# A change to a kernel

A Trainium2 kernel in raw Bass. Each change is traced through the code before it is run; then its result is given, and at the end why.

## The inputs

From the reference program:

~~~python
kernel_name = 'mk_gnn_resnorm_d4_gnn_r8_89de73'
~~~

The reference program's inputs, by name, type and shape:

~~~text
x: float32 [12500, 64]
src: int32 [200000]
dst: int32 [200000]
edge_type_33: int32 [200000]
edge_weight1: float32 [200000, 1]
L0_gnn_relation_emb: float32 [32, 64]
L1_gnn_msg_W: float32 [2, 64, 129]
L1_gnn_msg_b: float32 [2, 64]
L1_gnn_gru_Wih: float32 [2, 192, 64]
L1_gnn_gru_bih: float32 [2, 192]
L1_gnn_gru_Whh: float32 [2, 192, 64]
L1_gnn_gru_bhh: float32 [2, 192]
L2_gnn_W1_l: float32 [64, 16]
L2_gnn_b1: float32 [16]
L2_gnn_W1_r: float32 [64, 16]
L2_gnn_W2_l: float32 [16, 64]
L2_gnn_b2: float32 [64]
L2_gnn_W2_r: float32 [16, 64]
L3_gnn_W1_l: float32 [128, 64]
L3_gnn_b1: float32 [128]
L3_gnn_W1_r: float32 [128, 64]
L3_gnn_W2_l: float32 [64, 128]
L3_gnn_b2: float32 [64]
L3_gnn_W2_r: float32 [64, 128]
~~~

## The kernel

This version passes the check below. Parts that the changes do not touch are left out, as marked.

~~~python
import concourse.bass as bass
from concourse import mybir
from contextlib import ExitStack
FP32 = mybir.dt.float32
BF16 = mybir.dt.bfloat16
I32 = mybir.dt.int32
I16 = mybir.dt.int16
ALU = mybir.AluOpType
ACT = mybir.ActivationFunctionType
AX = mybir.AxisListType
P = 128
D = 64
N = 12500
NB = -(-N // P)
LAST = N - (NB - 1) * P
E = 200000
EP, EC = 125, E // 125
R = 32
G = 32
QG = G // 4
GROUPS = 52
TILES = GROUPS * G
assert TILES >= E // P + NB and GROUPS % 2 == 0
ITERS = GROUPS // 2
W = D + 2
TW = 100
C_EE, C_NE, C_A, C_PP = 96, 97, 98, 99
RW = D + 2
CH = 5
HC = 40
NCH = HC // CH
GITERS = EC // HC // 2
KB = 7
NITERS = NB // KB
assert NITERS * KB == NB
MIN_NORM = 1e-15
MAX_NORM = 1.0 - 0.004
# ... lines 38 to 44 stand in the diff
    with ctx:
        def sb(name, shape, dt=FP32):
            return ctx.enter_context(nc.sbuf_tensor(name, shape, dt))
        def sem(name):
            return ctx.enter_context(nc.semaphore(name))
        payload = [nc.dram_tensor(f"payload_{k}", (TILES * P, 4), I32, kind="Internal").ap() for k in ("src", "dst")]
        block_rows = [nc.dram_tensor(f"block_rows_{k}", (2, TILES), I16, kind="Internal").ap() for k in ("src", "dst")]
        table_hyp = nc.dram_tensor("table_hyp", (NB * P, TW), FP32, kind="Internal").ap()
        table_lin = nc.dram_tensor("table_lin", (NB * P, D), FP32, kind="Internal").ap()
        xs = sb("xs", [P, NB, D])
        acc = sb("acc", [P, NB, W])
        tab = sb("tab", [P, NB, TW])
        rows = sb("rows", [P, 2, G, TW])
        onehot = sb("onehot", [P, 2, G, P])
        head0 = sb("head0", [P, G, TW])
        rel0 = sb("rel0", [P, G, RW])
        msg = sb("msg", [P, G, W])
        type_hot = sb("type_hot", [P, 2, G, R])
        sel_t = sb("sel_t", [P, 2, 4 * P])
        type_t = sb("type_t", [P, 2, P])
        pay = sb("pay", [P, 2, G, 4], I32)
        sc = sb("sc", [P, SLOTS, G])
        rowoff = sb("rowoff", [1, 2, TILES], I16)
# ... lines 68 to 70 left out
        ident = sb("ident", [P, P])
        iota_bf = sb("iota_bf", [P, NB], BF16)
        before = sb("before", [P, P], BF16)
        notbefore = sb("notbefore", [P, P], BF16)
        ones_bf = sb("ones_bf", [P, P], BF16)
# ... lines 76 to 78 left out
        head = [head0[:, :, :], flat_x[:, 0:G * TW].rearrange("p (t c) -> p t c", c=TW)]
        rel = [rel0[:, :, :], flat_x[:, G * TW:G * (TW + RW)].rearrange("p (t c) -> p t c", c=RW)]
        flat_rel = rel0[:, :, :].rearrange("p t c -> p (t c)")
        w_c1 = flat_rel[:, 0:2 * P].rearrange("p (l c) -> p l c", l=2)
        w_c2 = flat_rel[:, 2 * P:4 * P].rearrange("p (l c) -> p l c", l=2)
        w_cnt = flat_rel[0:D + 3, 6 * P:7 * P].rearrange("p (t c) -> p t c", t=2)
        b_c1 = flat_rel[:, 4 * P:4 * P + 2]
        b_c2 = flat_rel[:, 5 * P:6 * P].rearrange("p (l c) -> p l c", l=2)
        flat_head = head0[:, :, :].rearrange("p t c -> p (t c)")
        w_msg = flat_head[:, 0:2 * D].rearrange("p (t d) -> p t d", t=2)
        w_ih = flat_head[0:D + 1, 2 * D:8 * D].rearrange("p (t d) -> p t d", t=2)
        w_hh = flat_head[0:D + 1, 8 * D:14 * D].rearrange("p (t d) -> p t d", t=2)
        flat_rows = rows[:, :, :, :].rearrange("p a b c -> p (a b c)")
        big = flat_rows[:, 0:NB * D].rearrange("p (b d) -> p b d", d=D)
        y = tab[:, :, :].rearrange("p a b -> p (a b)")[:, 0:NB * D].rearrange("p (b d) -> p b d", d=D)
        flat_hot = onehot[:, :, :, :].rearrange("p a b c -> p (a b c)")
        hist = flat_hot.bitcast(BF16)[0:EP, 0:2 * HC * NB].rearrange("p (h c b) -> p h c b", h=2, b=NB)
# ... lines 96 to 102 stand in the diff
        picked = flat_rows[0:EP, 2500:2500 + CH * NB].rearrange("p (c b) -> p c b", b=NB)
        start_f = flat_rows[:, 3000:3000 + CH * NB].rearrange("p (c b) -> p c b", b=NB)
        count_f = flat_rows[:, 3500:3500 + CH * NB].rearrange("p (c b) -> p c b", b=NB)
        bucket = flat_rows[:, 4000:4000 + 6 * NB].rearrange("p (k b) -> p k b", b=NB)
        bucket_i = flat_rows.bitcast(I32)[:, 4600:4600 + 2 * NB].rearrange("p (k b) -> p k b", b=NB)
        TPP = TILES // P
        tile_no = flat_rows[:, 4800:4800 + TPP]
        tile_blk = flat_rows[:, 4820:4820 + TPP]
        tile_off = flat_rows.bitcast(I16)[:, 2 * 4840:2 * 4840 + 2 * TPP].rearrange("p (k t) -> p k t", k=2)
# ... lines 112 to 124 stand in the diff
        tick = {k: sem(f"tick_{k}") for k in ("sp", "pool", "dve", "act", "pe")}
        arrived = sem("arrived")
        loads = sem("loads")
        stores = sem("stores")
        cleared = sem("cleared")
        x_again = sem("x_again")
        S = {}
        for k in range(2):
            for n in ("hist_counted", "start_ready", "ranked", "rank_read", "staged", "hot_ready"):
                S[n, k] = sem(f"{n}_{k}")
            S["sent", k] = [sem(f"sent_{k}_{h}") for h in range(2)]
            for n in ("norms_asked", "norms_done", "q_staged", "q_transposed", "q_copied", "q_made", "q_kept"):
                S[n, k] = sem(f"{n}_{k}")
# ... lines 138 to 145 left out
        for n in range(4):
            for m in ("blk_staged", "blk_transposed", "blk_copied", "blk_mid", "blk_mid_kept", "blk_made", "blk_act", "blk_act2", "blk_back"):
# ... lines 148 to 150 left out
        def over(v, w):
            return v.unsqueeze(2).to_broadcast([v.shape[0], v.shape[1], w])
# ... lines 153 to 155 left out
        def await_reg(eng, who, s, v):
            eng.wait_ge(s, v)
            eng.sem_inc(tick[who], 1)
        pv = [p.rearrange("(g q t) k -> g q t k", q=P, t=G) for p in payload]
# ... lines 160 to 174 left out
        def _(sp):
# ... lines 176 to 180 left out
            for t, name in ((iota, "iota"), (ident, "ident")):
# ... lines 182 to 192 left out
            with sp.Fori(0, GROUPS) as g:
                for k in range(2):
                    sp.dma_start(pv[k][bass.ds(g, 1)].rearrange("a q t k -> (a q) t k"), fill).then_inc(stores, 16)
# ... lines 196 to 206 left out
            def load_rowoff(k):
                nonlocal n
                sp.dma_start(rowoff[0:1, :, :].rearrange("p k t -> p (k t)"),
                             block_rows[k].rearrange("k t -> (k t)").unsqueeze(0)).then_inc(loads, 16)
                n += 1
                sp.wait_ge(loads, n * 16)
            def run_pass(m, k):
                with sp.Fori(0, ITERS) as i:
                    for h in range(2):
                        await_reg(sp, "sp", S["rows_free", m], 2 * i + (h + 1))
                        sp.dma_start(pay[:, h, :, :],
                                     pv[k][bass.ds(2 * i + h, 1)].rearrange("a q t k -> (a q) t k")).then_inc(S["loaded", m][h], 16)
# ... lines 219 to 227 left out
            sp.wait_ge(S["q_kept", 0], NITERS)
# ... lines 229 to 231 left out
            sp.wait_ge(S["q_kept", 1], NITERS)
# ... lines 233 to 243 left out
                sp.dma_start(w_ih[D:D + 1, t, :], a["L1_gnn_gru_bih"][t:t + 1, :]).then_inc(x_again, 16)
                sp.dma_start(w_hh[0:D, t, :], a["WhhT"][t]).then_inc(x_again, 16)
                sp.dma_start(w_hh[D:D + 1, t, :], a["L1_gnn_gru_bhh"][t:t + 1, :]).then_inc(x_again, 16)
            for l, (h, names) in enumerate(((16, ("L2_gnn_W1_l", "L2_gnn_W1_r", "L2_gnn_W2_l", "L2_gnn_W2_r", "L2_b1c")),
                                            (128, ("L3_W1_lT", "L3_W1_rT", "L3_W2_lT", "L3_W2_rT", "L3_b1c")))):
                sp.dma_start(w_c1[0:D, l, 0:h], a[names[0]]).then_inc(x_again, 16)
                sp.dma_start(w_c1[D:P, l, 0:h], a[names[1]]).then_inc(x_again, 16)
                sp.dma_start(w_c2[0:h, l, 0:D], a[names[2]]).then_inc(x_again, 16)
                sp.dma_start(w_c2[0:h, l, D:P], a[names[3]]).then_inc(x_again, 16)
                sp.dma_start(b_c1[0:h, l:l + 1], a[names[4]]).then_inc(x_again, 16)
            sp.dma_start(b_c2[:, 0, :], a["L2_gnn_b2"].partition_broadcast(P)).then_inc(x_again, 16)
            sp.dma_start(b_c2[:, 1, :], a["L3_gnn_b2"].partition_broadcast(P)).then_inc(x_again, 16)
            meet(sp, BN["hop1"])
# ... lines 257 to 267 stand in the diff
            for l in range(2):
                run_pass(4 + 2 * l, 1)
                sp.wait_ge(S["blk_back", 12 + l], NITERS)
                store_table(table_lin, big)
                meet(sp, BN[f"c{l}a"])
                run_pass(5 + 2 * l, 1)
                if l == 0:
                    sp.wait_ge(S["blk_back", 12], NITERS + 1)
                    store_table(table_lin, xs[:, :, :])
                    meet(sp, BN["c0b"])
                else:
                    sp.wait_ge(S["blk_back", 13], NITERS + 1)
                    sp.dma_start(out[0:(NB - 1) * P, :].rearrange("(b p) d -> p b d", p=P), xs[:, 0:NB - 1, :]).then_inc(stores, 16)
# ... lines 281 to 285 left out
        def _(pool):
            meet(pool, B_CONST)
            for k in range(2):
                sent = S["sent", k]
                with pool.Fori(0, GITERS) as i:
                    for h in range(2):
                        await_reg(pool, "pool", S["staged", k], 2 * i + (h + 1))
                        for c in range(HC):
                            pool.indirect_dma_start(
                                out=payload[k][:, :], out_offset=bass.IndirectOffsetOnAxis(ap=addr[:, h, c:c + 1], axis=0),
                                in_=stage[:, h, c, :], in_offset=None).then_inc(sent[h], 16)
                for h in range(2):
                    pool.wait_ge(sent[h], GITERS * HC * 16)
# ... lines 299 to 301 left out
            def gather(m, i, h):
                table, width = (table_hyp, TW) if m < 2 else (table_lin, D)
                await_reg(pool, "pool", S["loaded", m][h], 16 * i + 16)
                await_reg(pool, "pool", S["rows_free", m], 2 * i + (h + 1))
                for t in range(G):
                    pool.indirect_dma_start(
                        out=rows[:, h, t, 0:width], out_offset=None, in_=table[:, :],
                        in_offset=bass.IndirectOffsetOnAxis(ap=pay[:, h, t, 0:1], axis=0)).then_inc(S["gathered", m][h], 16)
            def mix(m, g, h):
                hd, rl = head[h][:, :, 0:D], rel[h][:, :, 0:D]
                await_reg(pool, "pool", S["coefficients", m], g + 1)
                nc.gpsimd.tensor_tensor(rl, rl, over(EO[:, 3, :], D), ALU.mult).then_inc(S["mixed", m], 1)
# ... lines 314 to 316 left out
            def run_pass(m):
                if m < 2:
                    gather(m, 0, 0)
                    gather(m, 0, 1)
                    with pool.Fori(0, ITERS - 1) as i:
# ... lines 322 to 326 left out
                else:
                    with pool.Fori(0, ITERS) as i:
                        for h in range(2):
                            gather(m, i, h)
                for h in range(2):
                    pool.wait_ge(S["gathered", m][h], ITERS * G * 16)
# ... lines 333 to 337 left out
            meet(pool, BN["tab2"])
            run_pass(2)
            meet(pool, BN["gru0"])
            run_pass(3)
            meet(pool, BN["gru1"])
            for l in range(2):
                run_pass(4 + 2 * l)
                meet(pool, BN[f"c{l}a"])
                run_pass(5 + 2 * l)
                meet(pool, BN[f"c{l}b"])
        @block.tensor
        def _(pe):
# ... lines 350 to 370 stand in the diff
                                 start=True, stop=False, skip_group_check=True)
                with pe.Fori(0, GITERS) as i:
                    for h in range(2):
                        await_reg(pe, "pe", S["hot_ready", k], 2 * i + (h + 1 + 2 * GITERS))
                        for c in range(NCH):
                            hot_c = hist[:, h, c * CH:c * CH + CH, :].rearrange("p c b -> p (c b)")
                            nc.tensor.matmul(place[0:EP, 0:CH * NB], before[0:EP, 0:EP], hot_c,
                                             start=False, stop=False, skip_group_check=True).then_inc(S["ranked", k], 1)
                            await_reg(pe, "pe", S["rank_read", k], (2 * i + h) * NCH + (c + 1))
                            nc.tensor.matmul(place[0:EP, 0:CH * NB], notbefore[0:EP, 0:EP], hot_c,
                                             start=False, stop=False, skip_group_check=True)
                meet(pe, B_G[k])
            meet(pe, BN["x"])
            def make_q(k):
                with pe.Fori(0, NITERS) as i:
                    await_reg(pe, "pe", S["q_staged", k], i + 1)
                    for j in range(KB):
                        last = nc.tensor.transpose(bank[j // 4][0:D, (j % 4) * P:(j % 4) * P + P], st_u[:, j, 0:D], ident[:, :])
                    last.then_inc(S["q_transposed", k], 1)
                    await_reg(pe, "pe", S["q_copied", k], i + 1)
                    for j in range(KB):
                        last = nc.tensor.matmul(bank[2][:, j * R:j * R + R], st_uT[0:D, j, :], relT[:, :], start=True, stop=True)
                    last.then_inc(S["q_made", k], 1)
            regs = [pe.alloc_register(f"head_block_{j}") for j in range(4)]
            def turn(m, g, h, q):
                await_reg(pe, "pe", S["fetch_copied", m], g * QG + (q + 1))
                for j in range(4):
                    nc.tensor.transpose(ps_sel[q % 2][:, j * P:j * P + P], onehot[:, h, 4 * q + j, :], ident[:, :])
                nc.tensor.transpose(ps_rel[q % 2][:, 0:P], type_hot[:, h, 4 * q:4 * q + 4, :].rearrange("p a b -> p (a b)"),
                                    ident[:, :]).then_inc(S["transposed", m], 1)
            def fetch(m, g, h, q):
                pe.load(regs, rowoff[0:1, 1, bass.ds(g * G + 4 * q, 4)])
                await_reg(pe, "pe", S["sel_copied", m], g * QG + (q + 1))
                for j in range(4):
                    b = pe.snap(regs[j], min_val=0, max_val=(NB - 1) * TW)
                    nc.tensor.matmul(ps_head[q % 2][:, j * TW:j * TW + TW], sel_t[:, q % 2, j * P:j * P + P],
                                     flat_tab[:, bass.ds(b, TW)], start=True, stop=True)
# ... lines 408 to 417 left out
            def sum_group(m, g, h):
# ... lines 419 to 421 left out
                for q in range(QG):
                    await_reg(pe, "pe", S["accumulated", m], g * QG + (q + 1))
                    for j in range(4):
                        t = 4 * q + j
                        mv = head[h][:, t, 0:W] if hyp else rows[:, h, t, 0:W]
                        last = nc.tensor.matmul(ps_sum[q % 2][:, j * W:j * W + W], onehot[:, h, t, :], mv, start=True, stop=True)
                    last.then_inc(S["scattered", m], 1)
            def run_pass(m):
                if m < 2:
                    fetch_group(m, 0, 0)
                    with pe.Fori(0, ITERS - 1) as i:
                        fetch_group(m, 2 * i + 1, 1)
                        sum_group(m, 2 * i, 0)
                        fetch_group(m, 2 * i + 2, 0)
                        sum_group(m, 2 * i + 1, 1)
                    fetch_group(m, GROUPS - 1, 1)
                    sum_group(m, GROUPS - 2, 0)
                    sum_group(m, GROUPS - 1, 1)
                else:
                    with pe.Fori(0, ITERS) as i:
                        for h in range(2):
                            await_reg(pe, "pe", S["hot_made", m], 2 * i + (h + 1))
                            await_reg(pe, "pe", S["gathered", m][h], (i + 1) * (G * 16))
                            sum_group(m, 2 * i + h, h)
# ... lines 446 to 472 stand in the diff
                    await_reg(pe, "pe", S["blk_staged", s], i + 1)
                    for j in range(KB):
                        last = nc.tensor.transpose(bank[j // 4][:, (j % 4) * P:(j % 4) * P + P], st_u[:, j, :], ident[:, :])
                    last.then_inc(S["blk_transposed", s], 1)
                    await_reg(pe, "pe", S["blk_copied", s], i + 1)
                    for j in range(KB):
                        last = nc.tensor.matmul(bank[2 + j // 4][:, (j % 4) * P:(j % 4) * P + P], w_c1[:, l, :], st_uT[:, j, :],
                                                start=True, stop=True)
                    last.then_inc(S["blk_mid", s], 1)
                    await_reg(pe, "pe", S["blk_mid_kept", s], i + 1)
                    for j in range(KB):
                        last = nc.tensor.matmul(bank[4 + j // 4][:, (j % 4) * P:(j % 4) * P + P], st_hT[:, j, :], w_c2[:, l, :],
                                                start=True, stop=True)
                    last.then_inc(S["blk_made", s], 1)
# ... lines 487 to 507 left out
        def _(act):
# ... lines 509 to 519 left out
            def make_q(k):
                with act.Fori(0, NITERS) as i:
                    await_reg(act, "act", S["q_transposed", k], i + 1)
                    nc.scalar.copy(st_uT[0:D, 0:4, :], bank[0][0:D, :].rearrange("p (b c) -> p b c", c=P))
                    nc.scalar.copy(st_uT[0:D, 4:KB, :], bank[1][0:D, 0:(KB - 4) * P].rearrange("p (b c) -> p b c", c=P)
                                   ).then_inc(S["q_copied", k], 1)
            def run_pass(m):
# ... lines 527 to 529 left out
                act.sem_inc(S["fetch_copied", m], 2)
# ... lines 531 to 550 left out
                def group(g, h, ahead):
                    answer(g, h, 1, T1, T1, ACT.Tanh)
                    for _ in range(AHEAD[0]):
                        next(ahead, None)
                    answer(g, h, 2, U1, U2, ACT.Sqrt)
                    for _ in range(AHEAD[1]):
# ... lines 557 to 565 left out
                with act.Fori(0, ITERS - 1) as i:
# ... lines 567 to 580 left out
            make_q(1)
            meet(act, BN["hop0"])
            run_pass(1)
            root(1, 3)
            root(1, 4)
            meet(act, BN["hop1"])
            meet(act, BN["tab2"])
            def copy_turned(s, both):
                nc.scalar.copy(st_uT[:, 0:4, :], bank[0][:, :].rearrange("p (b c) -> p b c", c=P))
                last = nc.scalar.copy(st_uT[:, 4:KB, :], bank[1][:, 0:(KB - 4) * P].rearrange("p (b c) -> p b c", c=P))
                if both:
                    nc.scalar.copy(st_xT[0:D + 3, 0:4, :], bank[2][0:D + 3, :].rearrange("p (b c) -> p b c", c=P))
                    last = nc.scalar.copy(st_xT[0:D + 3, 4:KB, :], bank[3][0:D + 3, 0:(KB - 4) * P].rearrange("p (b c) -> p b c", c=P))
# ... lines 594 to 615 stand in the diff
            def conv(l):
                s = 12 + l
                with act.Fori(0, NITERS) as i:
                    await_reg(act, "act", S["blk_transposed", s], i + 1)
                    copy_turned(s, False)
                    await_reg(act, "act", S["blk_mid", s], i + 1)
                    nc.scalar.activation(st_hT[:, 0:4, :], bank[2][:, :].rearrange("p (b c) -> p b c", c=P), ACT.Relu, bias=b_c1[:, l:l + 1])
                    nc.scalar.activation(st_hT[:, 4:KB, :], bank[3][:, 0:(KB - 4) * P].rearrange("p (b c) -> p b c", c=P), ACT.Relu,
                                         bias=b_c1[:, l:l + 1]).then_inc(S["blk_mid_kept", s], 1)
            run_pass(2)
            gru(0)
            meet(act, BN["gru0"])
            run_pass(3)
            gru(1)
            meet(act, BN["gru1"])
            for l in range(2):
# ... lines 632 to 635 left out
                act.wait_ge(S["blk_act2", 12 + l], 1)
                nc.scalar.activation(stat[:, 1, :], stat[:, 0, :], ACT.Sqrt).then_inc(S["blk_act", 12 + l], 1)
                meet(act, BN[f"c{l}b"])
        @block.vector
        def _(dve):
            V = nc.vector
            def tt(o, x, y_, op, last=True):
                r = V.tensor_tensor(o, x, y_, op)
                if last:
# ... lines 645 to 670 left out
            V.memset(ones_bf[:, :], 1.0)
            dve.drain()
            meet(dve, B_CONST)
            V.tensor_copy(iota_bf[:, :], iota[:, 0:NB])
            tt(start_f.rearrange("p c b -> p (c b)")[:, 0:P], ident[:, :], iota[:, :], ALU.mult)
# ... lines 676 to 678 left out
            V.tensor_scalar(bucket[:, 0, 0:1], stat[:, 0, 0:1], float(TPP), None, ALU.mult)
            TY = keyf
# ... lines 681 to 683 left out
            ty0 = hist[:, 0, :, :].rearrange("p c b -> p (c b)")[:, 0:EC]
            ts(ty0, TY, 0.0, ALU.is_equal)
            stt(TY, ty0, float(R), TY, ALU.mult, ALU.add)
            V.tensor_copy(edges_in[:, 2, :], TY)
            V.tensor_copy(stat[:, 5, 0:TPP], tile_no)
            dve.drain()
            def make_hist(h, c0):
                V.tensor_tensor(hist[:, h, :, :], over(keyf[:, bass.ds(c0, HC)], NB),
                                iota_bf[0:EP, :].unsqueeze(1).to_broadcast([EP, HC, NB]), ALU.is_equal)
            for k in range(2):
                key = edges_in[:, k, :]
                tmpi = flat_rows.bitcast(I32)[0:EP, 2500:2500 + EC]
                V.tensor_scalar(tmpi, key, 7, None, ALU.arith_shift_right)
# ... lines 697 to 708 stand in the diff
                rsum(bucket[:, 1, :], count_f.rearrange("p c b -> p b c"))
                ts(bucket[:, 2, :], bucket[:, 1, :], float(P - 1), ALU.add)
                V.tensor_copy(bucket_i[:, 0, :], bucket[:, 2, :])
                dve.drain()
                V.tensor_scalar(bucket_i[:, 1, :], bucket_i[:, 0, :], 7, None, ALU.arith_shift_right)
                dve.drain()
                V.tensor_copy(bucket[:, 2, :], bucket_i[:, 1, :])
                V.memset(bucket[:, 3, :], 1.0)
                dve.drain()
                V.tensor_tensor_scan(bucket[:, 4, :], bucket[:, 3, :], bucket[:, 2, :], 0.0, ALU.mult, ALU.add)
                dve.drain()
                tt(bucket[:, 5, :], bucket[:, 4, :], bucket[:, 2, :], ALU.subtract)
                ts(start_f[:, 0, :], bucket[:, 5, :], float(P), ALU.mult)
                for c in range(1, CH):
                    tt(start_f[:, c, :], start_f[:, c - 1, :], count_f[:, c - 1, :], ALU.add)
                tt(tile_cmp, over(stat[:, 5, 0:TPP], NB), bucket[:, 4, :].unsqueeze(1).to_broadcast([P, TPP, NB]), ALU.is_ge)
                rsum(tile_blk, tile_cmp)
                ts(tile_blk, tile_blk, float(NB - 1), ALU.min)
                V.tensor_scalar(tile_off[:, 0, :], tile_blk, float(W), None, ALU.mult)
                V.tensor_scalar(tile_off[:, 1, :], tile_blk, float(TW), None, ALU.mult)
                dve.drain().then_inc(S["start_ready", k], 1)
                with dve.Fori(0, GITERS) as i:
                    for h in range(2):
                        c0 = i * (2 * HC) + h * HC
                        make_hist(h, c0)
                        dve.drain().then_inc(S["hot_ready", k], 1)
                        await_reg(dve, "dve", S["sent", k][h], i * (HC * 16))
                        V.tensor_copy(stage[:, h, :, 0], edges_in[:, 1 - k, bass.ds(c0, HC)])
                        V.tensor_scalar(stage[:, h, :, 1], edges_in[:, k, bass.ds(c0, HC)], P - 1, None, ALU.bitwise_and)
                        V.tensor_copy(stage[:, h, :, 2], edges_in[:, 2, bass.ds(c0, HC)])
                        V.tensor_copy(stage[:, h, :, 3].bitcast(FP32), edges_in[:, 3, bass.ds(c0, HC)].bitcast(FP32))
                        dve.drain()
                        for c in range(NCH):
                            await_reg(dve, "dve", S["ranked", k], (2 * i + h) * NCH + (c + 1))
                            V.tensor_tensor(picked, bank[1][0:EP, 0:CH * NB].rearrange("p (c b) -> p c b", b=NB),
                                            hist[:, h, c * CH:c * CH + CH, :], ALU.mult).then_inc(S["rank_read", k], 1)
                            dve.drain()
                            rsum(posf[:, c * CH:c * CH + CH], picked)
# ... lines 747 to 749 left out
                        V.tensor_scalar(posi[:, 2, :], posi[:, 0, :], 7, G - 1, ALU.arith_shift_right, ALU.bitwise_and)
                        V.tensor_scalar(posi[:, 3, :], posi[:, 0, :], -(P * G), None, ALU.bitwise_and)
# ... lines 752 to 757 left out
            tt(big[:, 0:4, :], relblk[:, :, 0:D], relblk[:, :, 0:D], ALU.mult)
            rsum(relblk[:, :, D], big[:, 0:4, :])
            V.tensor_copy(tab[:, :, 0:D], xs[:, :, :])
            V.memset(msg[:, :, D:W], 1.0)
            V.memset(rows[:, :, :, D:W], 1.0)
            meet(dve, BN["x"])
            def squares(v, o):
                tt(big, v, v, ALU.mult)
                rsum(o, big)
            def prepare(k):
# ... lines 768 to 770 left out
                dve.wait_ge(S["norms_done", k], 1)
                ts(stat[:, 1, :], stat[:, 1, :], MIN_NORM, ALU.max)
                dve.drain().then_inc(S["norms_asked", k], 1)
                dve.wait_ge(S["norms_done", k], 2)
                recip(stat[:, 3, :], stat[:, 1, :])
                tt(stat[:, 4, :], stat[:, 2, :], stat[:, 3, :], ALU.mult)
                V.tensor_copy(tab[:, :, C_NE], stat[:, 1, :])
                V.tensor_copy(tab[:, :, C_A], stat[:, 4, :])
                tt(stat[:, 3, :], stat[:, 4, :], stat[:, 4, :], ALU.mult)
                tt(tab[:, :, C_PP], stat[:, 3, :], stat[:, 0, :], ALU.mult)
                with dve.Fori(0, NITERS) as i:
                    V.tensor_copy(st_u[:, :, 0:D], tab[:, bass.ds(i * KB, KB), 0:D])
                    dve.drain().then_inc(S["q_staged", k], 1)
# ... lines 784 to 790 stand in the diff
            def answered(m, g, n):
                await_reg(dve, "dve", S["answered", m], 5 * g + n)
            def both(v):
                return v.unsqueeze(1).to_broadcast([P, 2, G])
            def four(v):
                return v.unsqueeze(1).to_broadcast([P, 4, G])
            def messages(m, g, h, between, meanwhile):
                t_, hd, rl, hot_ = rows[:, h, :, :], head[h], rel[h], type_hot[:, h, :, :]
                prod = msg[:, :, 0:D]
                ss, aa, pp = hd[:, :, C_EE], hd[:, :, C_A], hd[:, :, C_PP]
                TT, TS, STT, level = V.tensor_tensor, V.tensor_scalar, V.scalar_tensor_tensor, dve.drain
                MUL, ADD, SUB, MAX = ALU.mult, ALU.add, ALU.subtract, ALU.max
                SH, HY, RT = Q4[:, 0:2, :], Q4[:, 1:3, :], Q4[:, 2:4, :]
# ... lines 804 to 950 left out
                TT(hd[:, :, 0:D], hd[:, :, 0:D], over(EO[:, 0, :], D), MUL)
                TT(t_[:, :, 0:D], t_[:, :, 0:D], over(EO[:, 1, :], D), MUL)
                V.memset(hd[:, :, D:D + 1], 1.0)
                V.tensor_copy(hd[:, :, D + 1], pay[:, h, :, 3].bitcast(FP32))
                level()
                TT(hd[:, :, 0:D], hd[:, :, 0:D], t_[:, :, 0:D], ADD)
                dve.drain().then_inc(S["rows_free", m], 1)
            def make_hot(m, i, h):
                await_reg(dve, "dve", S["loaded", m][h], 16 * i + 16)
                V.tensor_tensor(onehot[:, h, :, :], over(pay[:, h, :, 1], P),
                                iota[:, :].unsqueeze(1).to_broadcast([P, G, P]), ALU.is_equal)
                if m < 2:
                    V.tensor_tensor(type_hot[:, h, :, :], over(pay[:, h, :, 2], R),
                                    iota[:, 1:R + 1].unsqueeze(1).to_broadcast([P, G, R]), ALU.is_equal)
# ... lines 965 to 975 stand in the diff
                            dve.drain()
                    dve.drain().then_inc(S["accumulated", m], 1)
            def hyp_group(m, i, h, between, meanwhile):
                await_reg(dve, "dve", S["gathered", m][h], (i + 1) * (G * 16))
                await_reg(dve, "dve", S["fetch_copied", m], (2 * i + h) * QG + (QG + 2))
                messages(m, 2 * i + h, h, between, meanwhile)
            def run_pass(m):
                V.memset(acc[:, :, :], 0.0)
                dve.drain()
                dve.sem_inc(S["rows_free", m], 2)
                dve.sem_inc(S["accumulated", m], 2)
                if m < 2:
                    make_hot(m, 0, 0)
                    hyp_group(m, 0, 0, lambda: None, lambda: make_hot(m, 0, 1))
                    with dve.Fori(0, ITERS - 1) as i:
# ... lines 991 to 994 left out
                else:
                    with dve.Fori(0, ITERS) as i:
                        for h in range(2):
                            make_hot(m, i, h)
                            await_reg(dve, "dve", S["gathered", m][h], (i + 1) * (G * 16))
                            add_sums(m, 2 * i + h)
                            dve.sem_inc(S["rows_free", m], 1)
                meet(dve, BN[f"pass{m}"])
            def hop(k, n0):
                ts(stat[:, 2, :], acc[:, :, D], 1.0, ALU.max)
                recip(stat[:, 2, :], stat[:, 2, :])
                tt(acc[:, :, 0:D], acc[:, :, 0:D], over(stat[:, 2, :], D), ALU.mult)
                squares(acc[:, :, 0:D], stat[:, 0, :])
# ... lines 1008 to 1011 left out
                tt(acc[:, :, 0:D], acc[:, :, 0:D], over(stat[:, 2, :], D), ALU.mult)
            def layernorm(v, ask_s, done_s, done_n):
                rsum(stat[:, 2, :], v)
                ts(stat[:, 2, :], stat[:, 2, :], 1.0 / D, ALU.mult)
                tt(v, v, over(stat[:, 2, :], D), ALU.subtract)
                squares(v, stat[:, 0, :])
                ts(stat[:, 0, :], stat[:, 0, :], 1.0 / D, ALU.mult, LN_EPS, ALU.add)
# ... lines 1019 to 1021 left out
                tt(xs[:, :, :], v, over(stat[:, 1, :], D), ALU.mult)
# ... lines 1023 to 1025 left out
            V.tensor_copy(degree[:, :, :], acc[:, :, D:W])
            hop(0, 3)
            V.tensor_copy(tab[:, :, 0:D], acc[:, :, 0:D])
            dve.drain()
            prepare(1)
            meet(dve, BN["hop0"])
            run_pass(1)
            V.memset(xs[64:128, NB - 1, :], 0.0)
            V.memset(flat_rel[:, 0:7 * P], 0.0)
            dve.drain().then_inc(cleared, 1)
            hop(1, 3)
            dve.wait_ge(x_again, 28 * 16)
            stt(acc[:, :, 0:D], tab[:, :, 0:D], 0.5, acc[:, :, 0:D], ALU.mult, ALU.add)
            stt(acc[:, :, 0:D], xs[:, :, :], 1.25, acc[:, :, 0:D], ALU.mult, ALU.add)
            layernorm(acc[:, :, 0:D], S["norms_asked", 1], S["norms_done", 1], 4)
            V.memset(rows[:, :, :, D:W], 1.0)
            meet(dve, BN["hop1"])
            meet(dve, BN["tab2"])
# ... lines 1044 to 1070 stand in the diff
                    dve.drain().then_inc(S["blk_back", s], 1)
                V.memset(rows[:, :, :, D:W], 1.0)
            def conv_a(l):
                s = 12 + l
                ts(stat[:, 4, :], acc[:, :, D], 1.0, ALU.max)
                recip(stat[:, 4, :], stat[:, 4, :])
                tt(acc[:, :, 0:D], acc[:, :, 0:D], over(stat[:, 4, :], D), ALU.mult)
                with dve.Fori(0, NITERS) as i:
                    bl = bass.ds(i * KB, KB)
                    V.tensor_copy(st_u[:, :, 0:D], acc[:, bl, 0:D])
                    V.tensor_copy(st_u[:, :, D:P], xs[:, bl, :])
                    dve.drain().then_inc(S["blk_staged", s], 1)
                    await_reg(dve, "dve", S["blk_made", s], i + 1)
                    for b, w in ((0, 4), (4, KB - 4)):
                        v = bank[4 + b // 4][:, 0:w * P].rearrange("p (b c) -> p b c", c=P)
                        V.tensor_copy(big[:, bass.ds(i * KB + b, w), :], v[:, :, 0:D])
                        V.tensor_copy(y[:, bass.ds(i * KB + b, w), :], v[:, :, D:P])
                    dve.drain().then_inc(S["blk_back", s], 1)
            def conv_b(l):
                s = 12 + l
                tt(acc[:, :, 0:D], acc[:, :, 0:D], over(stat[:, 4, :], D), ALU.mult)
                tt(y, y, acc[:, :, 0:D], ALU.add)
                tt(y, y, b_c2[:, l, :].unsqueeze(1).to_broadcast([P, NB, D]), ALU.add)
                tt(y, y, xs[:, :, :], ALU.add)
                layernorm(y, S["blk_act2", s], S["blk_act", s], 1)
                dve.drain().then_inc(S["blk_back", s], 1)
                V.memset(rows[:, :, :, D:W], 1.0)
# ... lines 1098 to 1103 left out
            for l in range(2):
# ... lines 1105 to 1107 left out
                V.memset(rows[:, :, :, D:W], 1.0)
# ... lines 1109 to 1112 left out
def kernel(**inputs):
# ... lines 1114 to 1118 left out
    for k in ("src", "dst", "edge_type_33", "edge_weight1"):
        x[k] = x[k].reshape(EP, EC)
# ... lines 1121 to 1129 left out
    x["ident"] = _np.eye(P, dtype=_np.float32)
# ... lines 1131 to 1140 left out
~~~

## The check

Each version is built for the chip and then run in the instruction-level simulator with its race detector on. The run must end, and the outputs must be finite and agree with the reference within bounds. A version can fail by a data race, a semaphore race, a deadlock, NaN or inf, wrong values, a read of memory that it has not written, or a refusal by the build. The simulator fills memory that was never written with NaN and refuses most reads of bytes that still belong to an earlier tile.

## Change 1, to the kernel above

~~~diff
--- before.py
+++ after.py
@@ -38,7 +38,7 @@
 ARTANH_MAX = 1.0 - 1e-7
 LN_EPS = 1e-5
 PASSES = 8
-AHEAD = (3, 2)
+AHEAD = (2, 1)
 SLOTS = 56
 def build(nc, a, out):
     ctx = ExitStack()
@@ -96,7 +96,7 @@
         flat_tab = tab[:, :, :].rearrange("p a b -> p (a b)")
         edges_in = flat_tab.bitcast(I32)[0:EP, 0:4 * EC].rearrange("p (k c) -> p k c", k=4)
         stage = flat_rows.bitcast(I32)[0:EP, 0:2 * HC * 4].rearrange("p (h c k) -> p h c k", h=2, k=4)
-        keyf = flat_rows[0:EP, 400:400 + EC]
+        keyf = flat_rows.bitcast(BF16)[0:EP, 800:800 + EC]
         addr = flat_rows.bitcast(I32)[0:EP, 2100:2100 + 2 * HC].rearrange("p (h c) -> p h c", h=2)
         posf = flat_rows[0:EP, 2200:2200 + HC]
         posi = flat_rows.bitcast(I32)[0:EP, 2250:2250 + 4 * HC].rearrange("p (k c) -> p k c", k=4)
@@ -112,13 +112,13 @@
         tile_cmp = flat_rows[:, 4900:4900 + TPP * NB].rearrange("p (t b) -> p t b", b=NB)
         fill = msg[:, :, :].rearrange("p a b -> p (a b)").bitcast(I32)[:, 0:G * 4].rearrange("p (t k) -> p t k", k=4)
         hot = flat_hot
-        st_u = hot[:, 0:KB * P].rearrange("p (b c) -> p b c", c=P)
-        st_x = hot[:, 1000:1000 + KB * (D + 3)].rearrange("p (b c) -> p b c", c=D + 3)
-        st_uT = hot[:, 1500:1500 + KB * P].rearrange("p (b c) -> p b c", c=P)
-        st_xT = hot[:, 2500:2500 + KB * P].rearrange("p (b c) -> p b c", c=P)
-        st_hT = hot[:, 3500:3500 + KB * P].rearrange("p (b c) -> p b c", c=P)
-        st_g = hot[:, 4500:4500 + KB * 256].rearrange("p (b c) -> p b c", c=256)
-        st_o = hot[:, 6400:6400 + KB * D].rearrange("p (b c) -> p b c", c=D)
+        def part(width, at=[0]):
+            v = hot[:, at[0]:at[0] + KB * width].rearrange("p (b c) -> p b c", c=width)
+            at[0] += KB * width
+            return v
+        st_us, st_xs = [part(P), part(P)], [part(D + 3), part(D + 3)]
+        st_uT, st_xT, st_hT, st_g, st_o = part(P), part(P), part(P), part(256), part(D)
+        st_u = st_us[0]
         bank = [ctx.enter_context(nc.psum_tensor(f"bank{i}", [P, 512], FP32)) for i in range(8)]
         ps_sel, ps_rel, ps_head, ps_sum = bank[0:2], bank[2:4], bank[4:6], bank[6:8]
         ps_all = bank
@@ -257,11 +257,11 @@
             store_table(table_lin, xs[:, :, :])
             meet(sp, BN["tab2"])
             run_pass(2, 0)
-            sp.wait_ge(S["blk_back", 10], NITERS)
+            sp.wait_ge(S["blk_back", 10], NITERS + 1)
             store_table(table_lin, y)
             meet(sp, BN["gru0"])
             run_pass(3, 0)
-            sp.wait_ge(S["blk_back", 11], NITERS + 1)
+            sp.wait_ge(S["blk_back", 11], NITERS + 2)
             store_table(table_lin, xs[:, :, :])
             load_rowoff(1)
             meet(sp, BN["gru1"])
@@ -350,21 +350,19 @@
             meet(pe, B_CONST)
             for k in range(2):
                 totals = bank[0]
-                pe.wait_ge(S["hot_ready", k], 1)
-                nc.tensor.matmul(totals[:, 0:CH * NB], ones_bf[0:EP, :], hist[:, 0, 0:CH, :].rearrange("p c b -> p (c b)"),
-                                 start=True, stop=False, skip_group_check=True)
-                for c in range(1, NCH):
-                    last = nc.tensor.matmul(totals[:, 0:CH * NB], ones_bf[0:EP, :],
-                                            hist[:, 0, c * CH:c * CH + CH, :].rearrange("p c b -> p (c b)"),
-                                            start=False, stop=False, skip_group_check=True)
-                last.then_inc(S["hist_counted", k], 1)
-                with pe.Fori(0, 2 * GITERS - 1) as i:
-                    await_reg(pe, "pe", S["hot_ready", k], i + 2)
+                def count(h, first):
                     for c in range(NCH):
                         last = nc.tensor.matmul(totals[:, 0:CH * NB], ones_bf[0:EP, :],
-                                                hist[:, 0, c * CH:c * CH + CH, :].rearrange("p c b -> p (c b)"),
-                                                start=False, stop=False, skip_group_check=True)
+                                                hist[:, h, c * CH:c * CH + CH, :].rearrange("p c b -> p (c b)"),
+                                                start=first and c == 0, stop=False, skip_group_check=True)
                     last.then_inc(S["hist_counted", k], 1)
+                for h in range(2):
+                    pe.wait_ge(S["hot_ready", k], h + 1)
+                    count(h, h == 0)
+                with pe.Fori(0, GITERS - 1) as i:
+                    for h in range(2):
+                        await_reg(pe, "pe", S["hot_ready", k], 2 * i + (h + 3))
+                        count(h, False)
                 place = bank[1]
                 pe.wait_ge(S["start_ready", k], 1)
                 nc.tensor.matmul(place[0:EP, 0:CH * NB], ident[:, 0:EP], start_f.rearrange("p c b -> p (c b)"),
@@ -446,27 +444,37 @@
                 meet(pe, BN[f"pass{m}"])
             def gru(t):
                 s = 10 + t
-                with pe.Fori(0, NITERS) as i:
-                    await_reg(pe, "pe", S["blk_staged", s], i + 1)
+                def turn_blocks(step, h):
+                    await_reg(pe, "pe", S["blk_staged", s], step + 1)
                     for j in range(KB):
-                        nc.tensor.transpose(bank[j // 4][:, (j % 4) * P:(j % 4) * P + P], st_u[:, j, :], ident[:, :])
+                        nc.tensor.transpose(bank[j // 4][:, (j % 4) * P:(j % 4) * P + P], st_us[h][:, j, :], ident[:, :])
                     for j in range(KB):
-                        last = nc.tensor.transpose(bank[2 + j // 4][0:D + 3, (j % 4) * P:(j % 4) * P + P], st_x[:, j, :], ident[:, :])
+                        last = nc.tensor.transpose(bank[2 + j // 4][0:D + 3, (j % 4) * P:(j % 4) * P + P], st_xs[h][:, j, :], ident[:, :])
                     last.then_inc(S["blk_transposed", s], 1)
-                    await_reg(pe, "pe", S["blk_copied", s], i + 1)
+                def gates(step):
+                    await_reg(pe, "pe", S["blk_copied", s], step + 1)
                     for j in range(KB):
                         o = bank[4 + j // 4][0:D, (j % 4) * P:(j % 4) * P + P]
                         nc.tensor.matmul(o, w_msg[:, t, :], st_uT[:, j, :], start=True, stop=False)
                         last = nc.tensor.matmul(o, w_cnt[:, t, :], st_xT[0:D + 3, j, :], start=False, stop=True)
                     last.then_inc(S["blk_mid", s], 1)
-                    await_reg(pe, "pe", S["blk_mid_kept", s], i + 1)
+                    await_reg(pe, "pe", S["blk_mid_kept", s], step + 1)
                     for j in range(KB):
-                        bk, o = bank[j // 2], (j % 2) * 256
+                        bk, o = bank[4 + j // 2], (j % 2) * 256
                         nc.tensor.matmul(bk[:, o:o + P], st_hT[0:D + 1, j, :], w_ih[:, t, 0:P], start=True, stop=False)
                         nc.tensor.matmul(bk[:, o:o + P], st_xT[0:D + 1, j, :], w_hh[:, t, 0:P], start=False, stop=True)
                         nc.tensor.matmul(bk[:, o + P:o + P + D], st_hT[0:D + 1, j, :], w_ih[:, t, P:3 * D], start=True, stop=True)
                         last = nc.tensor.matmul(bk[:, o + P + D:o + 256], st_xT[0:D + 1, j, :], w_hh[:, t, P:3 * D], start=True, stop=True)
                     last.then_inc(S["blk_made", s], 1)
+                turn_blocks(0, 0)
+                with pe.Fori(0, NITERS // 2 - 1) as i:
+                    gates(2 * i)
+                    turn_blocks(2 * i + 1, 1)
+                    gates(2 * i + 1)
+                    turn_blocks(2 * i + 2, 0)
+                gates(NITERS - 2)
+                turn_blocks(NITERS - 1, 1)
+                gates(NITERS - 1)
             def conv(l):
                 s = 12 + l
                 with pe.Fori(0, NITERS) as i:
@@ -594,22 +602,32 @@
                 last.then_inc(S["blk_copied", s], 1)
             def gru(t):
                 s = 10 + t
-                with act.Fori(0, NITERS) as i:
-                    await_reg(act, "act", S["blk_transposed", s], i + 1)
+                def turned(step):
+                    await_reg(act, "act", S["blk_transposed", s], step + 1)
                     copy_turned(s, True)
-                    await_reg(act, "act", S["blk_mid", s], i + 1)
+                def gates(step, more):
+                    await_reg(act, "act", S["blk_mid", s], step + 1)
                     nc.scalar.copy(st_hT[0:D, 0:4, :], bank[4][0:D, :].rearrange("p (b c) -> p b c", c=P))
                     nc.scalar.copy(st_hT[0:D, 4:KB, :], bank[5][0:D, 0:(KB - 4) * P].rearrange("p (b c) -> p b c", c=P)
                                    ).then_inc(S["blk_mid_kept", s], 1)
-                    await_reg(act, "act", S["blk_made", s], i + 1)
+                    await_reg(act, "act", S["blk_made", s], step + 1)
+                    await_reg(act, "act", S["blk_back", s], step + 1)
                     for b in range(4):
                         w = min(2, KB - 2 * b)
-                        v = bank[b][:, 0:w * 256].rearrange("p (b c) -> p b c", c=256)
+                        v = bank[4 + b][:, 0:w * 256].rearrange("p (b c) -> p b c", c=256)
                         nc.scalar.activation(st_g[:, 2 * b:2 * b + w, 0:P], v[:, :, 0:P], ACT.Sigmoid)
                         last = nc.scalar.copy(st_g[:, 2 * b:2 * b + w, P:256], v[:, :, P:256])
                     last.then_inc(S["blk_act", s], 1)
-                    await_reg(act, "act", S["blk_act2", s], i + 1)
+                    if more:
+                        turned(step + 1)
+                    await_reg(act, "act", S["blk_act2", s], step + 1)
                     nc.scalar.activation(st_o[:, :, :], st_g[:, :, P:P + D], ACT.Tanh).then_inc(S["blk_act", s], 1)
+                turned(0)
+                with act.Fori(0, NITERS // 2 - 1) as i:
+                    gates(2 * i, True)
+                    gates(2 * i + 1, True)
+                gates(NITERS - 2, True)
+                gates(NITERS - 1, False)
                 if t == 1:
                     act.wait_ge(S["blk_act2", s], NITERS + 1)
                     nc.scalar.activation(stat[:, 1, :], stat[:, 0, :], ACT.Sqrt).then_inc(S["blk_act", s], 1)
@@ -697,12 +715,14 @@
                 dve.drain()
                 V.tensor_copy(keyf, tmpi)
                 dve.drain()
-                V.tensor_tensor(hist[:, 0, :, :], over(keyf[:, 0:HC], NB), iota_bf[0:EP, :].unsqueeze(1).to_broadcast([EP, HC, NB]),
-                                ALU.is_equal).then_inc(S["hot_ready", k], 1)
-                with dve.Fori(0, 2 * GITERS - 1) as i:
-                    await_reg(dve, "dve", S["hist_counted", k], i + 1)
-                    make_hist(0, (i + 1) * HC)
+                for h in range(2):
+                    make_hist(h, h * HC)
                     dve.drain().then_inc(S["hot_ready", k], 1)
+                with dve.Fori(0, GITERS - 1) as i:
+                    for h in range(2):
+                        await_reg(dve, "dve", S["hist_counted", k], 2 * i + (h + 1))
+                        make_hist(h, i * (2 * HC) + (h + 2) * HC)
+                        dve.drain().then_inc(S["hot_ready", k], 1)
                 dve.wait_ge(S["hist_counted", k], 2 * GITERS)
                 V.tensor_copy(count_f.rearrange("p c b -> p (c b)"), bank[0][:, 0:CH * NB])
                 dve.drain()
@@ -784,7 +804,7 @@
                     await_reg(dve, "dve", S["q_made", k], i + 1)
                     V.tensor_copy(tab[:, bass.ds(i * KB, KB), D:D + R], bank[2][:, 0:KB * R].rearrange("p (b c) -> p b c", c=R))
                     dve.drain().then_inc(S["q_kept", k], 1)
-            regs = [dve.alloc_register(f"sum_block_{j}") for j in range(8)]
+            regs = [dve.alloc_register(f"sum_block_{j}") for j in range(16)]
             flat_acc = acc[:, :, :].rearrange("p a b -> p (a b)")
             def ask(m):
                 dve.drain().then_inc(S["asked", m], 1)
@@ -965,11 +985,11 @@
                 dve.drain().then_inc(S["hot_made", m], 1)
             def add_sums(m, g):
                 for q in range(QG):
-                    if q % 2 == 0:
-                        dve.load(regs, rowoff[0:1, 0, bass.ds(g * G + 4 * q, 8)])
+                    if q % 4 == 0:
+                        dve.load(regs, rowoff[0:1, 0, bass.ds(g * G + 4 * q, 16)])
                     await_reg(dve, "dve", S["scattered", m], g * QG + (q + 1))
                     for j in range(4):
-                        b = dve.snap(regs[4 * (q % 2) + j], min_val=0, max_val=(NB - 1) * W)
+                        b = dve.snap(regs[4 * (q % 4) + j], min_val=0, max_val=(NB - 1) * W)
                         V.tensor_tensor(flat_acc[:, bass.ds(b, W)], flat_acc[:, bass.ds(b, W)],
                                         ps_sum[q % 2][:, j * W:j * W + W], ALU.add)
                         if j < 3:
@@ -1044,27 +1064,40 @@
             def gru(t):
                 s = 10 + t
                 xin = xs if t == 0 else y
+                dve.sem_inc(S["blk_back", s], 1)
                 V.memset(st_hT[D:D + 1, :, :], 1.0)
-                V.memset(st_x[:, :, D:D + 1], 1.0)
-                dve.drain()
-                with dve.Fori(0, NITERS) as i:
-                    bl = bass.ds(i * KB, KB)
+                for h in range(2):
+                    V.memset(st_xs[h][:, :, D:D + 1], 1.0)
+                dve.drain()
+                def stage_blocks(step, h):
+                    bl, st_x, st_n = bass.ds(step * KB, KB), st_xs[h], st_us[h]
                     V.tensor_copy(st_x[:, :, 0:D], xin[:, bl, :])
                     V.tensor_copy(st_x[:, :, D + 1:D + 3], degree[:, bl, :])
-                    V.tensor_copy(st_u[:, :, 0:D], acc[:, bl, 0:D])
+                    V.tensor_copy(st_n[:, :, 0:D], acc[:, bl, 0:D])
                     dve.drain()
-                    V.tensor_tensor(st_u[:, :, D:P], st_x[:, :, 0:D], st_x[:, :, D + 1:D + 2].to_broadcast([P, KB, D]), ALU.mult)
+                    V.tensor_tensor(st_n[:, :, D:P], st_x[:, :, 0:D], st_x[:, :, D + 1:D + 2].to_broadcast([P, KB, D]), ALU.mult)
                     dve.drain().then_inc(S["blk_staged", s], 1)
-                    await_reg(dve, "dve", S["blk_act", s], 2 * i + 1)
+                def finish(step, h):
+                    bl, st_x = bass.ds(step * KB, KB), st_xs[h]
+                    await_reg(dve, "dve", S["blk_act", s], 2 * step + 1)
                     tt(st_g[:, :, P + D:256], st_g[:, :, P + D:256], st_g[:, :, 0:D], ALU.mult)
                     tt(st_g[:, :, P:P + D], st_g[:, :, P:P + D], st_g[:, :, P + D:256], ALU.add)
                     dve.drain().then_inc(S["blk_act2", s], 1)
-                    await_reg(dve, "dve", S["blk_act", s], 2 * i + 2)
+                    await_reg(dve, "dve", S["blk_act", s], 2 * step + 2)
                     tt(st_x[:, :, 0:D], st_x[:, :, 0:D], st_g[:, :, D:P], ALU.mult)
                     ts(st_g[:, :, D:P], st_g[:, :, D:P], -1.0, ALU.mult, 1.0, ALU.add)
                     tt(st_o, st_o, st_g[:, :, D:P], ALU.mult)
                     V.tensor_tensor(y[:, bl, :], st_o, st_x[:, :, 0:D], ALU.add)
                     dve.drain().then_inc(S["blk_back", s], 1)
+                stage_blocks(0, 0)
+                with dve.Fori(0, NITERS // 2 - 1) as i:
+                    stage_blocks(2 * i + 1, 1)
+                    finish(2 * i, 0)
+                    stage_blocks(2 * i + 2, 0)
+                    finish(2 * i + 1, 1)
+                stage_blocks(NITERS - 1, 1)
+                finish(NITERS - 2, 0)
+                finish(NITERS - 1, 1)
                 if t == 1:
                     tt(y, y, xs[:, :, :], ALU.add)
                     layernorm(y, S["blk_act2", s], S["blk_act", s], 2 * NITERS + 1)
~~~

### Trace

1. The diff, in order.
 - `AHEAD` goes from (3, 2) to (2, 1): how often ACT advances the `ahead` generator.
 - `keyf` becomes bf16 at the same start byte.
 - The staging views in `hot` are packed by `part`, with two `st_us` and two `st_xs`.
 - SP's `blk_back` targets rise by one.
 - The histogram count phase alternates `hist[:, 0]` and `hist[:, 1]` (`hot_ready`, `hist_counted`, bank 0).
 - PE, ACT and DVE `gru` become pipelined, and the gate products move from banks 0-3 to 4-7.
 - `regs` grows to 16 and `add_sums` loads 16 entries at a time.

2. `AHEAD`. Can fewer early steps leave fetch work undone? `next(ahead, None)` only advances a generator; its body and the code after `range(AHEAD[1])` are left out. On PE, `fetch_group(m, 2*i+1, 1)` precedes `sum_group(m, 2*i, 0)`. DVE needs the next group's fetch only at `fetch_copied >= (2i+h)*QG + (QG+2)`, when it enters that group. Later copies therefore delay without forming a cycle, provided the remainder is consumed in the unseen tail. No printed line breaks this.

3. `keyf`. EC = 1600. Elements 800..2399 in bf16 are bytes 1600..4799, or fp32 words 400..1199. `stage` ends at word 320, `addr` starts at 2100 and `tmpi` at 2500, so nothing overlaps. Values are block numbers 0..97 and types up to 32, both exact in bf16. `stt(TY, ty0, float(R), TY, ...)` yields at most 32, and `tensor_copy(edges_in[:, 2, :], TY)` converts it back exactly. `make_hist` compares it with `iota_bf`, also small integers. A bf16 operand may start at any multiple of 2 bytes, which the Trainium skill's SBUF page allows. No sum lands in bf16.

4. `part`. The list `at` persists between calls:
 - two `P` parts: 0..1791;
 - two 67-wide parts: ..2729;
 - `st_uT` ..3625, `st_xT` ..4521, `st_hT` ..5417;
 - `st_g` ..7209, `st_o` ..7657.

 `onehot` holds 2*32*128 = 8192 per partition, so it fits with no overlap. `st_u` is `st_us[0]`, and DVE writes it before `make_q` and `conv` transpose it.

5. Count phase, GITERS = 20. DVE makes h = 0 and h = 1, so `hot_ready` is 1, then 2. Trip i = 0: it waits for `hist_counted` 1, rewrites half 0 from column 80 and signals 3; then it waits for 2, rewrites half 1 from column 120 and signals 4. Last trip i = 18: it waits for 37 and 38, starts at columns 1520 and 1560, ends at 1600, and signals 39 and 40. PE waits for 1, 2, then `2*i + (h+3)` up to 40, and increments `hist_counted` to 40, which is DVE's `2 * GITERS`. The ranking phase waits from `h + 1 + 2*GITERS` = 41, which matches. `start=first and c == 0` is true exactly once per k.

6. Does writing `hist[:, 1]` early in k = 1 race with k = 0's final `notbefore` matmul, which reads half 1? Before, the count phase wrote only half 0. `rank_read` is incremented before that matmul is issued, so it protects nothing here. PE executes `meet(pe, B_G[k])` after the matmul. DVE's end of the k loop falls in lines 752-757, left out. Its later rewriting of `tile_off` and `addr` for k = 1 points to a meeting there, but the line itself is not shown. It stays a residual doubt, not a finding.

7. GRU trip counts, NITERS = 14. PE: turn 0; six trips of gates 2i, turn 2i+1, gates 2i+1, turn 2i+2; then gates 12, turn 13, gates 13. ACT: `turned(0)`, gates 0..11 each turning the next, gates 12 turning 13, gates 13 turning none. DVE: stage 0; six trips of stage 2i+1, finish 2i, stage 2i+2, finish 2i+1; then stage 13, finish 12, finish 13. Every step occurs once on each engine, with the right half.

8. Is there a cycle? ACT in step n waits for `blk_transposed` n+2 before tanh n. PE turn n+1 follows its gates n, whose `blk_copied` and `blk_mid_kept` ACT gave earlier. It needs `blk_staged` n+2, and DVE stages n+1 before finish n. ACT also waits for `blk_back >= n+1`: n = 0 is met by `dve.sem_inc(S["blk_back", s], 1)`; n = 1 needs finish 0, which needs tanh 0, already issued by ACT; n = 13 needs 14 = 1 + 13 finishes. Everything is reachable.

9. Semaphore values. `blk_act` is 2n+1 after the gates and 2n+2 after tanh, as `finish` waits. For t = 1 the layer norm asks `blk_act2` 15 and awaits `blk_act` 29, unchanged. `blk_back` ends at 15 for t = 0 and 16 for t = 1 after the trailing drain, matching SP's `NITERS + 1` and `NITERS + 2`. All of its increments come from DVE.

10. PSUM. Turn n+1 rewrites banks 0-3 after PE passed `blk_copied` n+1, so ACT has read them. The made products of step n write banks 4-7 after `blk_mid_kept` n+1, when ACT's copies from banks 4 and 5 are done. Mid n+1 rewrites banks 4-5 after `blk_copied` n+2, posted by `turned(n+1)`, behind ACT's reads of 4-7 on a queue the skill's PSUM page calls strict FIFO. j = 6 lands in bank 7, columns 0..255, which is what `w = 1` reads. Each accumulating pair is issued back to back, so a later `start` in the bank clears only finished groups.

11. SBUF reuse.
 - Stage n+2 rewrites `st_us[h]` and `st_xs[h]` after finish n. That finish waited for `blk_act` 2n+1, behind `blk_made` n+1, behind PE's transposes of step n.
 - `st_uT` and `st_xT` are rewritten by `turned(n+1)` after ACT's `blk_made` n+1 wait, so the products that read them are complete.
 - `st_hT` n+1 follows `blk_mid` n+2, later on PE than the made products.
 - `st_g` and `st_o` of step n are written only after `blk_back` n+1, which closes finish n-1.
 - For t = 1, stage reads y block n+1 while finish writes block n; both run on DVE and the blocks differ.

12. Initialisation. Both halves get column D = 1.0 by memset, columns 0..63 and 65..66 per stage, and `st_hT` row 64 is set at partition 64. Columns 64..127 of `st_us[h]` come from the multiply after a drain. The transposes read no unwritten column.

13. `add_sums`. QG = 8: loads at q = 0 and q = 4 take entries g*32..+15 and +16..+31. `regs[4 * (q % 4) + j]` has indices 0..15, and q = 7, j = 3 gives entry 31. The last group ends at 51*32 + 31 = 1663 < TILES = 1664. Each `snap` follows its load. Whether 16 registers fit, or one load may fill 16, the Trainium skill does not say.

14. Weighing. The riskiest new access is ACT's write of `st_g` a step ahead of DVE, closed by `await_reg(act, "act", S["blk_back", s], step + 1)`. Left over are unseen matters: the register budget, DVE's meeting at `B_G[k]` and the tail of `ahead`. No printed line fails, so the forecast is that the version passes.

Verdict before the run: it passes the check (chance of passing: 83 in 100).

### Result

The version passed the check.

## Why change 1 passed

A near version failed with a data race:

~~~text
RaceCondition: Single-core race (core 0)
WRITE(onehot) without proper synchronization with prior op READ(onehot) which is DVE instruction #18084, but this WRITE is only synchronized with DVE instructions through #18081.
Prior Instruction I-14969 : DVE TensorTensor out=[dt.float32@onehot_set+7210:[[8192, 128], [1, 448]]] in=[dt.float32@onehot_set+7210:[[8192, 128], [1, 448]], dt.float32@onehot_set+5482:[[8192, 128], [256, 7], [1, 64]]] op=AluOpType.mult 
Current Instruction I-9393 : ACT Activation out=[dt.float32@onehot_set+5418:[[8192, 128], [256, 2], [1, 128]]] in=[dt.float32@bank4_set:[[512, 128], [256, 2], [1, 128]], 0, 1, 0] func=ActivationFunctionType.Sigmoid 
~~~

From that version to this one:

~~~diff
--- before.py
+++ after.py
@@ -258,9 +258,9 @@
             meet(sp, BN["tab2"])
             run_pass(2, 0)
-            sp.wait_ge(S["blk_back", 10], NITERS)
+            sp.wait_ge(S["blk_back", 10], NITERS + 1)
             store_table(table_lin, y)
             meet(sp, BN["gru0"])
             run_pass(3, 0)
-            sp.wait_ge(S["blk_back", 11], NITERS + 1)
+            sp.wait_ge(S["blk_back", 11], NITERS + 2)
             store_table(table_lin, xs[:, :, :])
             load_rowoff(1)
@@ -612,4 +612,5 @@
                                    ).then_inc(S["blk_mid_kept", s], 1)
                     await_reg(act, "act", S["blk_made", s], step + 1)
+                    await_reg(act, "act", S["blk_back", s], step + 1)
                     for b in range(4):
                         w = min(2, KB - 2 * b)
@@ -1064,4 +1065,5 @@
                 s = 10 + t
                 xin = xs if t == 0 else y
+                dve.sem_inc(S["blk_back", s], 1)
                 V.memset(st_hT[D:D + 1, :, :], 1.0)
                 for h in range(2):
~~~

The riskiest place is the single `st_g`/`st_o` pair, now shared by overlapping GRU steps. ACT writes step n+1's gates into `st_g`, while the second half of DVE's `finish` for step n still reads `st_g[:, :, D:P]`.

In the kernel before the change, DVE staged step n+1 only after finishing step n. ACT's wait on `blk_transposed` therefore reached back through PE and `blk_staged` to that finish. Now `stage_blocks` for step n+1 precedes `finish` of step n, so that chain ends too early. `blk_act2` does not close the gap either: DVE posts it before waiting for the tanh.

`await_reg(act, "act", S["blk_back", s], step + 1)` restores the order. With the seed of 1, a value of n+1 means finishes 0 to n-1 are done. SP's targets rise by one to match the seed.

The near version lacks these lines. Its message names DVE's multiply I-14969, reading `onehot_set+5482` (`st_g` starts at 5418, plus 64), against ACT's Sigmoid I-9393, writing at 5418 from bank 4. These are `tt(st_o, st_o, st_g[:, :, D:P], ALU.mult)` and the first gate activation.

The deciding rule, stated in the Trainium skill's architecture overview, is that engines run independently and only semaphores order them; the message applies it.

The trace in hindsight. The forecast was right. Step 11 decided it: "`st_g` and `st_o` of step n are written only after `blk_back` n+1, which closes finish n-1"; recounted, 1 + n is n+1. Step 8 showed that the wait forms no cycle, and step 9 that SP's 15 and 16 match. The packed offsets 5418 and 7210 in step 4 agree with the message.

No conclusion of the trace is false, but step 3's "No sum lands in bf16" is too broad: `stt(TY, ty0, float(R), TY, ALU.mult, ALU.add)` writes its sum into `TY`, which is the bf16 `keyf`. That sum is at most 32 and exact, as the same step says, so nothing rests on it.

Steps 2 and 6 rested on left-out lines (the `ahead` tail and DVE's meeting at `B_G[k]`), and step 13 left the 16-register load open. The pass settles those three for the build and the simulator; the chip was not run.

To carry over. When a loop is software-pipelined so that staging of the next step moves ahead of finishing the current one, recheck every buffer left single: a wait that used to imply "previous step finished" may now imply only "next step staged".
